# A change to a kernel

A Trainium2 kernel in raw Bass for eight cores. Each change is traced through the code before it is run; then its result is given, and at the end why.

## The inputs

From the reference program:

~~~python
kernel_name = 'mk_conv_seq_d2_conv_nchw256_258f44'
~~~

The reference program's inputs, by name, type and shape, before any split over the cores:

~~~text
x: float32 [4, 256, 64, 64]
L0_conv_theta_w: float32 [128, 256]
L0_conv_theta_b: float32 [128]
L0_conv_phi_w: float32 [128, 256]
L0_conv_phi_b: float32 [128]
L0_conv_g_w: float32 [128, 256]
L0_conv_g_b: float32 [128]
L0_conv_w_w: float32 [256, 128]
L0_conv_w_b: float32 [256]
L0_conv_gamma: float32 [256]
L0_conv_beta: float32 [256]
L1_conv_theta_w: float32 [32, 256]
L1_conv_theta_b: float32 [32]
L1_conv_phi_w: float32 [32, 256]
L1_conv_phi_b: float32 [32]
L1_conv_g_w: float32 [128, 256]
L1_conv_g_b: float32 [128]
L1_conv_out_w: float32 [256, 128]
L1_conv_out_b: float32 [256]
L1_conv_gamma: float32 [1]
~~~

## The kernel

This version passes the check below. Parts that the changes do not touch are left out, as marked.

~~~python
from contextlib import ExitStack
import concourse.bass as bass
from concourse import mybir
F32 = mybir.dt.float32
F32R = mybir.dt.float32r
ALU = mybir.AluOpType
ACT = mybir.ActivationFunctionType
AX = mybir.AxisListType
CORES = 8
P = 128
B, C, HW = 4, 256, 4096
W_IMG = 64
KT = C // P
CH = 512
NC = HW // CH
NP = B * NC
TL = CH // P
J = HW // 4
JC = J // P
NT = NC * B // CORES
D = C // 8
DV = C // 2
W1 = 2 * D + DV
PCH = CH // 4
NS = NT * TL
NE = NT * TL
AHEAD = 7
EARLY = 6
LAG = 2
PRING = 4
SLOTS = 2
BN_EPS = 1e-5
EXP_LN_SET = 6
XRING = 8
XTR = 6
X_LOADS = {20: 0, 22: 1, 24: 2, 26: 3, 27: 4, 28: 5, 30: 6, 31: 7}
X_SPLITS = {19: (0,), 21: (1,), 23: (2,), 27: (3,), 29: (4,), 30: (5,), 31: (6, 7)}
EARLY_CONSTS_FROM, LATE_CONSTS_FROM = 2, 16
FIRST_STAGE, STAGE_STEP = 1, 1
LEAD = 2
OWN_Y_EARLY = {30: 0, 31: 1}
LATE_SPLITS = 24
GPRING = 4
PROJECTED = "ttttttttgggggggg"
PROJECTIONS = [("tp" if kind == "t" else "g", PROJECTED[:i].count(kind)) for i, kind in enumerate(PROJECTED)]
WEIGHT_X_STEP = PROJECTIONS[PROJECTIONS.index(("tp", NC - 1)) + 1]
BANKS_P = 4
def shift_step(m):
    return TL * m + TL + 1 - AHEAD
def shift_of(s):
    return next((m for m in range(1, NT) if shift_step(m) == s), None)
W_GH, W_GL = 0, KT * DV
W_TA = W_GL + KT * DV
W_SET = W_TA + KT * P
XW = 2 * C + 2
SYMW = C + 2
GRAM_A, GRAM_B, GRAM_C = 0, 1, 2
S_VAR, S_RT, S_S, S_H, S_CW, S_D, S_FB, S_GB, S_BT, S_BG, S_RG, S_V, S_EPS, S_W = \
    0, 2, 4, 6, 8, 12, 14, 16, 18, 19, 20, 22, 24, 26
V_WB, V_GAM, V_BETA, V_BO, V_BTP, V_BG, V_G, V_BP, V_W = 0, 2, 4, 6, 8, 9, 10, 11, 12
SYM, TEE, KAY, ZEE, COV, STAGES = 0, 1, 2, 3, 4, 5
DVE_RESULTS = STAGES - 1
SIGNS = (1.0, 1.0, 1.0, -1.0, 1.0, -1.0 / B)
NX = len(SIGNS)
U_W = 2 * B + 1
COV_W = U_W + DV
ALL_W = COV_W + U_W + 2
def nonlocal_then_attention(nc, xT_in, x, wpT, wgtT, wtb, wwT, ww, w1T, woT, bgB, cols, eye, out):
    with ExitStack() as ctx:
        def sb(name, shape, dt=F32):
            return ctx.enter_context(nc.sbuf_tensor(name, shape, dt))
        def sem(name):
            return ctx.enter_context(nc.semaphore(name))
        with nc.sbuf_tensor("xl", [P, NC, 2, KT, CH], F32) as xl_t:
            pass
        with (nc.sbuf_tensor("expT", [P, PRING, 2, CH], F32) as expT,
              nc.sbuf_tensor("pT", [P, PRING, 2, 2, CH], F32R) as pT):
# ... lines 78 to 81 left out
        ident = sb("ident", [P, P])
# ... lines 83 to 90 left out
        hl = sb("hl", [P, 2, KT, SYMW])
        e_s, t1_s = sb("e", [P, KT, C]), sb("t1", [P, KT, DV])
        gb_s, k_s = sb("gb", [P, DV]), sb("k", [P, DV])
        st_s, z_s = sb("st", [P, DV + NX]), sb("z", [P, DV + NX + 1])
# ... lines 95 to 106 left out
        with (nc.sbuf_tensor("in_ring", [P, XRING, TL, C], F32) as xt_in,
              nc.sbuf_tensor("xT", [P, XTR, TL, XW], F32R) as xT_t):
# ... lines 109 to 114 left out
        oh, ol = sb("oh", [P, CH], F32R), sb("ol", [P, CH], F32R)
        ostage = sb("ostage", [P, KT, CH])
        y_t = sb("y", [P, NT, 2, CH], F32R)
        xadd = sb("xadd", [P, 2, KT, CH])
        nmax, den = sb("nmax", [P, 2, TL]), sb("den", [P, 2, TL])
        lnden, shift = sb("lnden", [P, TL]), sb("shift", [P, TL])
        shift_r, shift2 = sb("shift_r", [P, TL], F32R), sb("shift2", [P, TL, 2])
        psum = ctx.enter_context(nc.psum_tensor("psum", [P, 8, 512], F32))
        B_TP, B_STEP, B_O, B_Y = 4, 4, 6, 7
        def slot(e):
            o = 2 * (e % SLOTS)
            return psum[:, o:o + 2]
        def shift_bank(m):
            return psum[:, B_STEP] if m == 0 else psum[:, B_STEP + 1]
        xin = [sem(f"xin{i}") for i in range(XRING)]
        xin_first = [sem(f"xin_first{h}") for h in range(2)]
        consts, consts_late = sem("consts"), sem("consts_late")
        tr_hi, tr_lo = sem("tr_hi"), sem("tr_lo")
        ones_set, signs_set, biases_set = sem("ones_set"), sem("signs_set"), sem("biases_set")
        gram_mm, gram_hl, gram_ev = sem("gram_mm"), sem("gram_hl"), sem("gram_ev")
        mid_mm = sem("mid_mm")
        mid_ev = sem("mid_ev")
        bias_row_mm, bias_row_out, theta_mm, theta_out = sem("bias_row_mm"), sem("bias_row_out"), sem("theta_mm"), sem("theta_out")
        s_theta_mm, s_theta_out, z_out, z_cols = sem("s_theta_mm"), sem("s_theta_out"), sem("z_out"), sem("z_cols")
        own_mm, own_ev = sem("own_mm"), sem("own_ev")
        chain = sem("chain")
        var_mm = sem("var_mm")
        variance, root = sem("variance"), sem("root")
        d_ready, bias_mm, bias_ev = sem("d_ready"), sem("bias_mm"), sem("bias_ev")
        sw_ready, sww_ready = sem("sw_ready"), sem("sww_ready")
        w1_hi, w1_lo = sem("w1_hi"), sem("w1_lo")
# ... lines 146 to 155 left out
        th4 = [sem(f"th4_{i}") for i in range(NT)]
        phi_pool, phi_hi, phi_two, phi_lo = sem("phi_pool"), sem("phi_hi"), sem("phi_two"), sem("phi_lo")
        one_rows = sem("one_rows")
        g_mm, g_raw, g_bias = sem("g_mm"), sem("g_raw"), sem("g_bias")
        gt_mm, gt_hi, gt_lo = sem("gt_mm"), sem("gt_hi"), sem("gt_lo")
        e1_mm, mx, ex1, ln_done = sem("e1_mm"), sem("mx"), sem("ex1"), sem("ln_done")
        sh_all, sh_hi, sh_two = sem("sh_all"), sem("sh_hi"), sem("sh_two")
        sh_mm, sh_row = sem("sh_mm"), sem("sh_row")
        e2_mm, ex2, pt_hi, pt_lo = sem("e2_mm"), sem("ex2"), sem("pt_hi"), sem("pt_lo")
        pv_mm, o_hi, o_lo = sem("pv_mm"), sem("o_hi"), sem("o_lo")
        y_mm, y_ev, stored = sem("y_mm"), sem("y_ev"), [sem(f"stored{m}") for m in range(KT)]
        x_v = x.rearrange("(k p) n -> p k n", p=P)
        xT_v = xT_in.rearrange("b (c p t) k -> b c p t k", c=NC, p=P)
        out_v = out.rearrange("(k p) n -> p k n", p=P)
        def chunk_in(n):
            return 16 * (n // XRING + (n % XRING > 0))
        def half(h):
            return slice(h * TL // 2, (h + 1) * TL // 2)
        def xT_hi(n):
            return xT_t[:, n % XTR, :, 0:C]
        def xT_lo(n):
            return xT_t[:, n % XTR, :, C + 2:XW]
        def gram_bank(b, which):
            return psum[:, 2 + 3 * (b % 2) + which]
        def xs(p):
            return xs_t[:, p]
        def xl(p):
            return xl_t[:, p, 1]
        def smc(off, n=1, parts=P):
            return sm[0:parts, off:off + n]
        def wk(off, n):
            return wset[:, off:off + KT * n].rearrange("p (k n) -> p k n", k=KT)
        def bank(kind, p):
            return B_TP + PROJECTIONS.index((kind, p)) % BANKS_P
        def tp_bank(p):
            return bank("tp", p)
        def g_at(i):
            return PROJECTIONS[i][1] if 0 <= i < len(PROJECTIONS) and PROJECTIONS[i][0] == "g" else None
        def blocks_at(i):
            return [e for e in range(EARLY) if i == len(PROJECTIONS) - EARLY + e]
        def g_bank(p):
            return bank("g", p)
        def y_bank(t, m):
            return m if t == NT - 1 else B_Y
        def pooled(ap):
            return ap.rearrange("p (r i c j) -> p r c i j", i=2, j=2, c=W_IMG // 2)
        def pool_grid(ap):
            return ap.rearrange("p (r c) -> p r c", c=W_IMG // 2)
        early_consts = ((vc[:], cols), (wpT_s[:], wpT), (wtb_s[:], wtb), (ident[:], eye), (wgtT_s[:], wgtT), (bgB_s[:], bgB))
        late_consts = ((wwT_s[:], wwT), (ww_s[:, :, 0:DV], ww), (w1T_s[:], w1T), (wo_s[:], woT))
        def stages_at(n):
            return [(b, stage) for b in range(B) for stage in range(STAGES) if NC * (b + 1) + FIRST_STAGE + STAGE_STEP * stage == n]
        def own_bank(t):
            return psum[:, (4, 2, 3, 5)[t]]
        covu_flat = covu[:].rearrange("p s c -> p (s c)")
        def u_at(b):
            return covu[:, :, 2 * b:2 * b + 3]
        block = ctx.enter_context(nc.Block())
        @block.sync
        def _(sp):
            for n in range(NP):
                b, c = divmod(n, NC)
                if n >= XRING:
                    sp.wait_ge(tr_lo, n - XRING + 2)
                if n == 0:
                    for h in range(2):
                        sp.dma_start(xt_in[:, 0, half(h)], xT_v[0, 0][:, half(h)]).then_inc(xin_first[h], 16)
                else:
                    sp.dma_start(xt_in[:, n % XRING], xT_v[b, c]).then_inc(xin[n % XRING], 16)
                if 0 <= n - EARLY_CONSTS_FROM < len(early_consts):
                    sp.dma_start(*early_consts[n - EARLY_CONSTS_FROM]).then_inc(consts, 16)
                if 0 <= n - LATE_CONSTS_FROM < len(late_consts):
                    sp.dma_start(*late_consts[n - LATE_CONSTS_FROM]).then_inc(consts_late, 16)
                if n in X_LOADS:
                    p = X_LOADS[n]
                    sp.dma_start(xl(p), x_v[:, :, p * CH:(p + 1) * CH]).then_inc(xst[p], 16)
            for m in range(NT):
                sp.wait_ge(th_hi, m + 1)
                sp.dma_start(theta4[2 * D:3 * D, m].bitcast(F32), theta4[0:D, m].bitcast(F32)).then_inc(th4[m], 16)
            def load_xadd(t):
                sp.dma_start(xadd[:, t % 2], x_v[:, :, t * CH:(t + 1) * CH]).then_inc(xadd_in[t % 2], 16)
            load_xadd(0)
            load_xadd(1)
            for t in range(NT):
                for m in range(KT):
                    sp.wait_ge(y_ev, KT * t + m + 1)
                    sp.dma_start(out_v[:, m, t * CH:(t + 1) * CH], ostage[:, m]).then_inc(stored[m], 16)
                if t + 2 < NT:
                    load_xadd(t + 2)
            for m in range(KT):
                sp.wait_ge(stored[m], 16 * NT)
        @block.gpsimd
        def _(pool):
            nc.gpsimd.memset(xT_t[:, :, :, C:C + 2].bitcast(F32), 1.0).then_inc(ones_set, 1)
            nc.gpsimd.memset(smc(S_EPS), BN_EPS)
            for i, sign in enumerate(SIGNS):
                nc.gpsimd.memset(signs[:, i:i + 1], sign)
                ins = nc.gpsimd.memset(theta_bias[:, i:i + 1], sign if i % 3 else 0.0)
            nc.gpsimd.memset(offs[:], 0.0).then_inc(signs_set, 1)
            pool.wait_ge(signs_set, 1)
            pool.wait_ge(consts, 16 * len(early_consts))
            nc.gpsimd.tensor_copy(z_s[:, DV + NX:DV + NX + 1], wtb_s[:, C:C + 1])
            nc.gpsimd.tensor_scalar(theta_bias[:], theta_bias[:], wtb_s[:, C:C + 1], None, ALU.mult).then_inc(biases_set, 1)
            pool.wait_ge(biases_set, 1)
            for b in range(B):
                pool.wait_ge(s_theta_out, b + 1)
                nc.gpsimd.tensor_tensor(z_s[:, DV:DV + NX], st_s[:, DV:DV + NX], theta_bias[:], ALU.add).then_inc(z_cols, 1)
            pool.wait_ge(gram_mm, NP)
            pool.wait_ge(tr_lo, NP + 1)
            pool.wait_ge(z_cols, B)
            nc.gpsimd.memset(phi4[3 * D:3 * D + 2].bitcast(F32), 1.0).then_inc(one_rows, 1)
            pool.wait_ge(one_rows, 1)
            def keys_out(p):
                part = slice(p * PCH, (p + 1) * PCH)
                pool.wait_ge(phi_hi, p + 1)
                nc.gpsimd.tensor_scalar(phi4[0:D, part], phib[D:2 * D, p % 2], 1.0, 1.0, ALU.mult, ALU.mult).then_inc(phi_two, 1)
                pool.wait_ge(phi_two, p + 1)
                nc.gpsimd.tensor_tensor(phi4[2 * D:3 * D, part], phib[D:2 * D, p % 2], phi4[D:2 * D, part], ALU.subtract).then_inc(phi_lo, 1)
                pool.wait_ge(phi_lo, p + 1)
            for p in range(NC):
                keys_out(p)
            def probs_hi(s):
                pool.wait_ge(ex2, 2 * (s + 1))
                if s >= PRING:
                    pool.wait_ge(pv_mm, s - PRING + 1)
                nc.gpsimd.tensor_scalar(pT[:, s % PRING, 0], expT[:, s % PRING], 1.0, 1.0, ALU.mult, ALU.mult).then_inc(pt_hi, 1)
            for s in range(NS):
                probs_hi(s)
        @block.scalar
        def _(act):
            def gram_out(b):
                act.wait_ge(gram_mm, NC * (b + 1))
                if b >= 2:
                    act.wait_ge(mid_ev, DVE_RESULTS * (b - 2) + 1)
                for m in range(KT):
                    ins = nc.scalar.activation(hl[:, b % 2, m], gram_bank(b, (GRAM_A, GRAM_B)[m])[:, 0:SYMW], ACT.Copy, scale=1.0 / HW)
                ins.then_inc(gram_hl, 1)
            def image_out(b, stage):
                if stage == SYM:
                    act.wait_ge(bias_row_mm, b + 1)
                    nc.scalar.copy(gb_s[:], psum[:, 1, C:C + P]).then_inc(bias_row_out, 1)
                elif stage == TEE:
                    act.wait_ge(theta_mm, b + 1)
                    nc.scalar.copy(r_s[:, :, 0:DV], psum[:, 0, 0:C].rearrange("p (k n) -> p k n", k=KT)).then_inc(theta_out, 1)
                elif stage == KAY:
                    act.wait_ge(s_theta_mm, b + 1)
                    if b >= 1:
                        act.wait_ge(z_cols, b)
                    nc.scalar.copy(st_s[:], psum[:, 0, C:C + P + NX]).then_inc(s_theta_out, 1)
                elif stage == ZEE:
                    act.wait_ge(mid_mm, STAGES * b + ZEE + 1)
                    nc.scalar.copy(z_s[:, 0:DV], psum[:, 1, 0:DV]).then_inc(z_out, 1)
            def own_v_out():
                act.wait_ge(own_mm, 1)
                nc.scalar.copy(vt_hi[:], psum[:, 1, 0:C].rearrange("p (k n) -> p k n", k=KT)).then_inc(vt_high, 1)
                nc.scalar.copy(v_s[:], psum[:, 1, C:2 * C]).then_inc(own_ev, 1)
            def own_a_out():
                act.wait_ge(own_mm, 2)
                nc.scalar.copy(a_s[:], psum[:, 1].rearrange("p (k n) -> p k n", k=KT)).then_inc(own_ev, 1)
            def own_y_hi(t):
                act.wait_ge(vx_mm, t + 1)
                nc.scalar.copy(y_t[:, t, 0], own_bank(t)).then_inc(vx_hi, 1)
            def split_hi(p):
                act.wait_ge(xst[p], 16)
                nc.scalar.copy(xs(p)[:, 0], xl(p)).then_inc(xs_hi, 1)
            for n in range(NP):
                if n == 0:
                    for h in range(2):
                        act.wait_ge(xin_first[h], 16)
                        nc.scalar.copy(xT_hi(0)[:, half(h)], xt_in[:, 0, half(h)]).then_inc(tr_hi, 1)
                    continue
                act.wait_ge(xin[n % XRING], chunk_in(n))
                if n >= XTR:
                    act.wait_ge(gram_mm, n - XTR + 1)
                nc.scalar.copy(xT_hi(n), xt_in[:, n % XRING]).then_inc(tr_hi, 1)
                if n % NC == FIRST_STAGE and n > NC:
                    gram_out(n // NC - 1)
                for b, stage in stages_at(n - LEAD):
                    image_out(b, stage)
                    if (b, stage) == (0, COV):
                        own_v_out()
                    if (b, stage) == (1, COV):
                        own_a_out()
                if n == LATE_SPLITS:
                    act.wait_ge(consts_late, 16 * len(late_consts))
                    nc.scalar.copy(w1_parts[:, :, 0:2 * D], w1T_s[:, :, DV:W1]).then_inc(w1_hi, 1)
                for p in X_SPLITS.get(n, ()):
                    split_hi(p)
# ... lines 344 to 355 left out
            act.wait_ge(wy_mm, 1)
            nc.scalar.copy(wy_parts[:, 0:2 * D], psum[:, 1, 448:448 + 2 * D]).then_inc(wy_hi, 1)
            def weight_tp_hi():
                act.wait_ge(w_sum, 1)
                nc.scalar.copy(wk(W_TA, P)[:, :, 0:2 * D], w32[:, :, DV:W1]).then_inc(w_hi, 1)
            def weight_g_hi():
                act.wait_ge(w_sum, 2)
                nc.scalar.copy(wk(W_GH, DV), w32[:, :, 0:DV]).then_inc(w_hi, 1)
            def scaled_w():
                for m in range(KT):
                    ins = nc.scalar.activation(sww_s[:, m], ww_s[:, m, 0:DV], ACT.Copy, scale=smc(S_S + m))
                ins.then_inc(sww_ready, 1)
            def theta_hi(p):
                act.wait_ge(th_mm, p + 1)
                if p == 0:
                    act.wait_ge(bias_ev, 1)
                nc.scalar.activation(theta4[0:D, p], psum[0:D, tp_bank(p)], ACT.Identity, bias=smc(S_BT, 1, D)).then_inc(th_hi, 1)
            def phi_hi_out(p):
                act.wait_ge(phi_pool, p + 1)
                if p >= 2:
                    act.wait_ge(phi_lo, p - 1)
                for place in (phib[D:2 * D, p % 2], phi4[D:2 * D, p * PCH:(p + 1) * PCH]):
                    ins = nc.scalar.activation(place, phip[D:2 * D, p % 2], ACT.Identity, bias=sm[D:2 * D, S_BT:S_BT + 1])
                ins.then_inc(phi_hi, 1)
            def bias_g(p):
                act.wait_ge(g_raw, p + 1)
                if p == 0:
                    act.wait_ge(bias_ev, 2)
                if p >= GPRING:
                    act.wait_ge(gt_mm, p - GPRING + 1)
                nc.scalar.activation(gpool[:, p % GPRING], graw[:, p % 2], ACT.Identity, bias=smc(S_BG)).then_inc(g_bias, 1)
            def turned_g_hi(p):
                act.wait_ge(gt_mm, p + 1)
                nc.scalar.copy(gT[:, 0, p], psum[:, g_bank(p), 0:P]).then_inc(gt_hi, 1)
            def exponent1(e):
                m, r = divmod(e, TL)
                act.wait_ge(mx, e + 1)
                if r == 0 and m >= 2:
                    act.wait_ge(ln_done, m - 1)
                nc.scalar.activation(slot(e), slot(e), ACT.Exp, bias=nmax[:, m % 2, r:r + 1],
                                     accum_out=den[:, m % 2, r:r + 1]).then_inc(ex1, 1)
                if r == TL - 1:
                    act.wait_ge(ex1, e + 1)
                    if m >= 1:
                        act.wait_ge(sh_all, m)
                    nc.scalar.activation(lnden[:], den[:, m % 2], ACT.Ln).then_inc(ln_done, 1)
            def shift_row(m):
                act.wait_ge(sh_mm, m + 1)
                nc.scalar.copy(theta4[3 * D:3 * D + 2, m], shift_bank(m)[0:2]).then_inc(sh_row, 1)
            def exponent2(s):
                if s >= PRING:
                    act.wait_ge(pt_lo, s - PRING + 1)
                for jj in range(2):
                    act.wait_ge(e2_mm, 2 * s + jj + 1)
                    nc.scalar.activation(expT[:, s % PRING, jj], psum[:, B_STEP + jj], ACT.Exp).then_inc(ex2, 1)
            def attn_hi(t):
                act.wait_ge(pv_mm, TL * (t + 1))
                if t >= 1:
                    act.wait_ge(y_mm, KT * t)
                nc.scalar.copy(oh[:], psum[:, B_O]).then_inc(o_hi, 1)
            def weight_x_hi():
                act.wait_ge(wx_mm, 1)
                nc.scalar.copy(wxh[:], psum[:, 2, 0:C]).then_inc(wx_hi, 1)
            for i, (kind, p) in enumerate(PROJECTIONS):
                if kind == "tp" and p < NT:
                    theta_hi(p)
                if i >= 1 and PROJECTIONS[i - 1][0] == "tp":
                    phi_hi_out(PROJECTIONS[i - 1][1])
                if kind == "tp":
# ... lines 425 to 428 left out
                    if p == NT:
                        scaled_w()
                else:
                    bias_g(p)
                if (kind, p) == WEIGHT_X_STEP:
# ... lines 434 to 443 left out
            for s in range(NS + LAG + 1):
                t, q = divmod(s - LAG, TL)
                if q == 0 and 1 <= t <= NT:
                    attn_hi(t - 1)
                if s < NS:
                    exponent2(s)
                if s + AHEAD - 1 < NE:
                    exponent1(s + AHEAD - 1)
                if shift_of(s) is not None:
                    shift_row(shift_of(s))
        @block.tensor
        def _(pe):
            def split_product(o, wh, wl, vh, vl, start, stop):
                nc.tensor.matmul(o, wh, vh, start=start, stop=False)
                nc.tensor.matmul(o, wl, vh, start=False, stop=False)
                return nc.tensor.matmul(o, wh, vl, start=False, stop=stop)
            def gram(n):
                b, c = divmod(n, NC)
                if n > 0:
                    pe.wait_ge(tr_lo, n + 2)
                else:
                    pe.wait_ge(ones_set, 1)
                if c == 0 and b >= 2:
                    pe.wait_ge(gram_ev, b - 1)
                for t in range(TL):
                    if n == 0 and t % (TL // 2) == 0:
                        pe.wait_ge(tr_lo, t // (TL // 2) + 1)
                    first, last = c == 0 and t == 0, c == NC - 1 and t == TL - 1
                    own = xT_t[:, n % XTR, t]
                    low = own[:, C + 2:XW]
                    nc.tensor.matmul(gram_bank(b, GRAM_C)[:, 0:SYMW], own[:, 0:P], own[:, 0:SYMW], start=first, stop=last)
                    nc.tensor.matmul(gram_bank(b, GRAM_A)[:, 0:SYMW], low[:, 0:P], own[:, 0:SYMW], start=first, stop=False)
                    nc.tensor.matmul(gram_bank(b, GRAM_B)[:, 0:SYMW], low[:, P:2 * P], own[:, 0:SYMW], start=first, stop=last)
                    ins = nc.tensor.matmul(gram_bank(b, GRAM_A)[:, SYMW:SYMW + P + 2], own[:, P:2 * P], own[:, P:SYMW], start=False, stop=last)
                ins.then_inc(gram_mm, 1)
            def image_product(b, stage):
                if stage == SYM:
                    pe.wait_ge(gram_hl, b + 1)
                    if b >= 1:
                        pe.wait_ge(mid_ev, DVE_RESULTS * b)
                    for m, k in ((0, 0), (0, 1), (1, 1)):
                        nc.tensor.transpose(psum[:, 0, m * C + k * P:m * C + (k + 1) * P], hl[:, b % 2, k, m * P:(m + 1) * P], ident[:])
                    pe.wait_ge(gram_ev, b + 1)
                    nc.tensor.transpose(psum[:, 0, C:C + P], s1[:, b % 2, 0, P:2 * P], ident[:]).then_inc(mid_mm, 1)
                    if b == 1:
                        pe.wait_ge(vt_parts, 1)
                    if 1 <= b <= 2:
                        pe.wait_ge(own_ev, b)
                    for k in range(KT):
                        nc.tensor.matmul(psum[:, 1, C:C + P], s1[:, b % 2, k, C:C + 1].to_broadcast([P, P]), wgtT_s[:, k, 0:DV],
                                         start=(k == 0), stop=False)
                    nc.tensor.matmul(psum[:, 1, C:C + P], ident[:], bgB_s[:], start=False, stop=True).then_inc(bias_row_mm, 1)
                elif stage == TEE:
                    pe.wait_ge(bias_row_out, b + 1)
                    pe.wait_ge(mid_ev, DVE_RESULTS * b + 1)
                    for m in range(KT):
                        for k in range(KT):
                            ins = nc.tensor.matmul(psum[:, 1, m * P:(m + 1) * P], e_s[:, k, m * P:(m + 1) * P], wgtT_s[:, k, 0:DV],
                                                   start=(k == 0), stop=(k == KT - 1))
                    ins.then_inc(mid_mm, 1)
                    for m in range(KT):
                        for k in range(KT):
                            ins = nc.tensor.matmul(psum[:, 0, m * P:(m + 1) * P], e_s[:, k, m * P:(m + 1) * P], wgtT_s[:, k, DV:C],
                                                   start=(k == 0), stop=(k == KT - 1))
                    ins.then_inc(theta_mm, 1)
                elif stage == KAY:
                    pe.wait_ge(mid_ev, DVE_RESULTS * b + 2)
                    for k in range(KT):
                        ins = nc.tensor.matmul(psum[:, 1, 3 * P:4 * P], wpT_s[:, k], t1_s[:, k], start=(k == 0), stop=(k == KT - 1))
                    ins.then_inc(mid_mm, 1)
                    pe.wait_ge(theta_out, b + 1)
                    for k in range(KT):
                        ins = nc.tensor.matmul(psum[:, 0, C:C + P + NX], wgtT_s[:, k, DV:C], r_s[:, k], start=(k == 0), stop=(k == KT - 1))
                    ins.then_inc(s_theta_mm, 1)
                elif stage == ZEE:
                    pe.wait_ge(s_theta_out, b + 1)
                    pe.wait_ge(mid_ev, DVE_RESULTS * b + 3)
                    nc.tensor.matmul(psum[:, 1, 0:P], st_s[:, 0:DV], k_s[:], start=True, stop=True).then_inc(mid_mm, 1)
                else:
                    pe.wait_ge(z_cols, b + 1)
                    pe.wait_ge(z_out, b + 1)
                    if b == 0:
                        pe.wait_ge(biases_set, 1)
                    nc.tensor.matmul(psum[:, 0, 0:P + NX + 1], k_s[:], z_s[:], start=True, stop=True).then_inc(mid_mm, 1)
            def own_v():
                for m in range(KT):
                    nc.tensor.matmul(psum[:, 1, m * P:(m + 1) * P], wtb_s[:, m * P:(m + 1) * P], k_s[:], start=True, stop=True)
                nc.tensor.matmul(psum[:, 1, C:2 * C], k_s[:], wtb_s[:, 0:C], start=True, stop=True).then_inc(own_mm, 1)
            def own_a():
                pe.wait_ge(consts_late, 16 * len(late_consts))
                for m in range(KT):
                    ins = nc.tensor.matmul(psum[:, 1, m * C:(m + 1) * C], wwT_s[:, m * P:(m + 1) * P], v_s[:], start=True, stop=True)
                ins.then_inc(own_mm, 1)
            def own_y(t):
                pe.wait_ge(xs_lo, t + 1)
                pe.wait_ge(vt_parts, 1)
                for k in range(KT):
                    ins = split_product(own_bank(t), vt_hi[:, k], vt_lo[:, k], xs(t)[:, 0, k], xs(t)[:, 1, k], k == 0, k == KT - 1)
                ins.then_inc(vx_mm, 1)
            for n in range(NP):
                gram(n)
                for b, stage in stages_at(n):
                    image_product(b, stage)
                    if (b, stage) == (0, COV):
                        own_v()
                    if (b, stage) == (1, COV):
                        own_a()
                if n in OWN_Y_EARLY:
                    own_y(OWN_Y_EARLY[n])
            def project_first(p, k):
                if p == 0 and k == 0:
                    pe.wait_ge(w1_lo, 1)
                if p <= 1 and k == 0:
                    pe.wait_ge(vx_lo, 1 if p == 0 else NT)
                w = w1_parts[:, k]
                split_product(psum[0:2 * D, tp_bank(p)], w[:, 0:2 * D], w[:, 2 * D:4 * D], xs(p)[:, 0, k], xs(p)[:, 1, k], k == 0, False)
# ... lines 560 to 571 left out
            for m in range(KT):
                ins = nc.tensor.matmul(psum[:, 0, m * C:m * C + ALL_W], wwT_s[:, m * P:(m + 1) * P], covu_flat[:, 0:ALL_W],
                                       start=True, stop=True)
            ins.then_inc(var_mm, 1)
            for part in first_parts:
                project_first(*part)
            def weight_product(at, cols):
                for m in range(KT):
                    for k in range(KT):
                        ins = nc.tensor.matmul(psum[:, at, m * W1 + cols.start:m * W1 + cols.stop], a_s[:, k, m * P:(m + 1) * P],
                                               sw1_s[:, k, cols], start=(k == 0), stop=(k == KT - 1))
                ins.then_inc(w_mm, 1)
# ... lines 584 to 594 left out
            def bias_g_product():
                for k in range(KT):
                    ins = nc.tensor.matmul(psum[:, 1, P:P + 1], w1T_s[:, k, 0:DV], smc(S_D + k), start=(k == 0), stop=(k == KT - 1))
                ins.then_inc(bias_mm, 1)
            def project_second(p):
                if p == 0:
                    pe.wait_ge(wy_lo, 1)
                split_product(psum[0:2 * D, tp_bank(p)], wy_parts[:, 0:2 * D], wy_parts[:, 2 * D:4 * D], y_t[:, p, 0], y_t[:, p, 1],
                              False, True).then_inc(th_mm, 1)
            def project_theta(p):
                pe.wait_ge(xs_lo, p + 1)
                if p == NT:
                    pe.wait_ge(w_lo, 1)
                x_p = xs(p)
                for k in range(KT):
                    w = wk(W_TA, P)[:, k]
                    ins = split_product(psum[0:2 * D, tp_bank(p)], w[:, 0:2 * D], w[:, 2 * D:4 * D], x_p[:, 0, k], x_p[:, 1, k],
                                        k == 0, k == KT - 1)
                ins.then_inc(th_mm, 1)
            def project_g(p):
                if p == 0:
                    pe.wait_ge(w_lo, 2)
                pe.wait_ge(xs_lo, p + 1)
                x_p = xs(p)
                for k in range(KT):
                    ins = split_product(psum[:, g_bank(p)], wk(W_GH, DV)[:, k], wk(W_GL, DV)[:, k], x_p[:, 0, k], x_p[:, 1, k],
                                        k == 0, k == KT - 1)
                ins.then_inc(g_mm, 1)
            def turn_g(p):
                pe.wait_ge(g_bias, p + 1)
                nc.tensor.transpose(psum[:, g_bank(p), 0:P], gpool[:, p % GPRING], ident[:]).then_inc(gt_mm, 1)
            def weight_x_product():
                pe.wait_ge(sww_ready, 1)
                for k in range(KT):
                    ins = nc.tensor.transpose(psum[:, 2, k * P:(k + 1) * P], sww_s[:, k], ident[:])
                ins.then_inc(wx_mm, 1)
            def energies1(e):
                m, r = divmod(e, TL)
                if r == 0:
                    pe.wait_ge(th4[m], 16)
# ... lines 635 to 645 left out
            def turn_shift(m):
                pe.wait_ge(sh_two, m + 1)
                if m == 0:
                    pe.wait_ge(gt_lo, PROJECTIONS[-BANKS_P][1] + 1)
                else:
                    pe.wait_ge(ex2, 2 * (shift_step(m) + 1))
                for r in range(TL):
                    ins = nc.tensor.transpose(shift_bank(m)[0:2, r * P:(r + 1) * P], shift2[:, r], ident[:])
                ins.then_inc(sh_mm, 1)
            def energies2(s):
# ... lines 656 to 661 left out
                for jj in range(2):
# ... lines 663 to 666 left out
                    nc.tensor.matmul(psum[:, B_STEP + jj], phi4[0:3 * D + 2, (2 * q + jj) * P:(2 * q + jj + 1) * P],
                                     theta4[0:3 * D + 2, t], start=True, stop=True).then_inc(e2_mm, 1)
            def attend(s):
                t, q = divmod(s, TL)
# ... lines 671 to 681 left out
            def x1_part(t, m):
                if t == 0 and m == 0:
                    pe.wait_ge(wx_lo, 1)
                    pe.wait_ge(gt_lo, NC)
                if t == NT - 1:
                    pe.wait_ge(ex1, NE)
                    pe.wait_ge(sh_row, NT)
                elif KT * t + m >= 1:
                    pe.wait_ge(y_ev, KT * t + m)
                part = slice(m * P, (m + 1) * P)
                split_product(psum[:, y_bank(t, m)], wxh[:, part], wxl[:, part], y_t[:, t, 0], y_t[:, t, 1], True, False)
            def convolve(t, m):
                pe.wait_ge(o_lo, t + 1)
                if t == 0 and m == 0:
                    pe.wait_ge(wo_done, 1)
                split_product(psum[:, y_bank(t, m)], woh[:, m * P:(m + 1) * P], wol[:, m * P:(m + 1) * P], oh[:], ol[:],
                              False, True).then_inc(y_mm, 1)
            for i, (kind, p) in enumerate(PROJECTIONS):
                if i >= BANKS_P:
# ... lines 701 to 726 left out
            for s in range(NS + LAG + 2):
                t, q = divmod(s - LAG, TL)
                if s < NS:
                    energies2(s)
                if s + AHEAD < NE:
                    energies1(s + AHEAD)
                if s == 0:
                    x1_part(0, 0)
                if q == 0 and 2 <= t < NT:
                    x1_part(t - 1, 0)
                if s == NS - 2:
# ... lines 738 to 741 left out
                if shift_of(s) is not None:
                    turn_shift(shift_of(s))
                if q == 0 and 1 <= t <= NT:
                    convolve(t - 1, 0)
                if q == 1 and 1 <= t <= NT:
                    if t < NT:
                        x1_part(t - 1, 1)
                    convolve(t - 1, 1)
        @block.vector
        def _(dve):
            tt, ts, stt, cp = nc.vector.tensor_tensor, nc.vector.tensor_scalar, nc.vector.scalar_tensor_tensor, nc.vector.tensor_copy
            steps = [0]
            def then(ins):
                steps[0] += 1
                ins.then_inc(chain, 1)
                dve.wait_ge(chain, steps[0])
            def gram_sum(b):
                dve.wait_ge(gram_hl, b + 1)
                s, low = s1[:, b % 2], hl[:, b % 2]
                stt(s[:, 0], gram_bank(b, GRAM_C)[:, 0:SYMW], 1.0 / HW, low[:, 0], ALU.mult, ALU.add)
                stt(s[:, 1, P:SYMW], gram_bank(b, GRAM_A)[:, SYMW:SYMW + P + 2], 1.0 / HW, low[:, 1, P:SYMW], ALU.mult, ALU.add)
                cp(s[:, 1, 0:P], low[:, 1, 0:P]).then_inc(gram_ev, 1)
                if b == 0:
                    dve.wait_ge(signs_set, 1)
                dve.wait_ge(gram_ev, b + 1)
                for k in range(KT):
                    ts(r_s[:, k, DV:DV + NX], signs[:], s[:, k, C:C + 1], None, ALU.mult)
            def image_result(b, stage):
# ... lines 770 to 773 left out
                if stage == SYM:
                    ins = tt(e_s[:], psum[:, 0].rearrange("p (k n) -> p k n", k=KT), s1[:, b % 2, :, 0:C], ALU.add)
                elif stage == TEE:
                    for m in range(KT):
                        ins = stt(t1_s[:, m], bgB_s[:], mean[:, m], psum[:, 1, m * P:(m + 1) * P], ALU.mult, ALU.add)
                elif stage == KAY:
                    dve.wait_ge(bias_row_out, b + 1)
                    ins = stt(k_s[:], gb_s[:], vc[:, V_BP:V_BP + 1], psum[:, 1, 3 * P:4 * P], ALU.mult, ALU.add)
                else:
                    columns = psum[:, 0, P:P + NX].rearrange("p (s c) -> p s c", s=2)
                    if b == 0:
                        cp(covu[:, 1, U_W:U_W + 2], psum[:, 0, P + 1:P + NX + 1:NX - 1])
                        then(tt(u_at(0), columns, offs[:], ALU.add))
                        ins = cp(covu[:, 0, U_W:COV_W], psum[:, 0, 0:P])
                    else:
                        tt(u_at(b), columns, offs[:], ALU.add).then_inc(chain, 1)
                        steps[0] += 1
                        ins = tt(covu[:, 0, U_W:COV_W], psum[:, 0, 0:P], covu[:, 0, U_W:COV_W], ALU.add)
                ins.then_inc(mid_ev, 1)
                if stage == COV and b == 0:
                    ts(minus_own[:], covu[:, :, 2], -1.0, None, ALU.mult)
                    then(ts(offs[:, :, 1:3], covu[:, :, 1:3], -1.0, None, ALU.mult))
                    then(nc.vector.memset(covu[:, :, 1], 0.0))
                elif stage == COV and b < B - 1:
                    dve.wait_ge(chain, steps[0])
                    then(tt(offs[:, :, 2], covu[:, :, 2 * b + 2], minus_own[:], ALU.add))
            def own_v_lo():
                dve.wait_ge(vt_high, 1)
                dve.wait_ge(own_ev, 1)
                tt(vt_lo[:], psum[:, 1, 0:C].rearrange("p (k n) -> p k n", k=KT), vt_hi[:], ALU.subtract).then_inc(vt_parts, 1)
            def split_x(p):
                dve.wait_ge(xs_hi, p + 1)
                tt(xs(p)[:, 1], xl(p), xs(p)[:, 0], ALU.subtract).then_inc(xs_lo, 1)
            for n in range(NP):
                b, c = divmod(n, NC)
                if n == 0:
                    for h in range(2):
                        dve.wait_ge(tr_hi, h + 1)
                        tt(xT_lo(0)[:, half(h)], xt_in[:, 0, half(h)], xT_hi(0)[:, half(h)], ALU.subtract).then_inc(tr_lo, 1)
                    continue
                dve.wait_ge(tr_hi, n + 2)
                tt(xT_lo(n), xt_in[:, n % XRING], xT_hi(n), ALU.subtract).then_inc(tr_lo, 1)
                if b >= 1 and c == FIRST_STAGE:
                    gram_sum(b - 1)
                for done, stage in stages_at(n - LEAD):
                    image_result(done, stage)
                    if (done, stage) == (0, COV):
                        own_v_lo()
                if n == LATE_SPLITS:
                    dve.wait_ge(consts_late, 16 * len(late_consts))
                    then(ts(gwo[:], wo_s[:], vc[:, V_G:V_G + 1], None, ALU.mult))
                    then(cp(woh[:], gwo[:]))
                    tt(wol[:], gwo[:], woh[:], ALU.subtract).then_inc(wo_done, 1)
                    dve.wait_ge(w1_hi, 1)
                    tt(w1_parts[:, :, 2 * D:4 * D], w1T_s[:, :, DV:W1], w1_parts[:, :, 0:2 * D], ALU.subtract).then_inc(w1_lo, 1)
                for p in X_SPLITS.get(n, ()):
                    split_x(p)
            def own_y_lo(t):
                dve.wait_ge(vx_hi, t + 1)
                tt(y_t[:, t, 1], own_bank(t), y_t[:, t, 0], ALU.subtract).then_inc(vx_lo, 1)
            own_y_lo(0)
            gram_sum(B - 1)
# ... lines 836 to 855 left out
            then(ins)
            then(tt(smc(S_D, KT), cw[:, :, 1], cw[:, :, 0], ALU.subtract))
            then(stt(smc(S_D, KT), products[:, :, U_W - 1], -1.0 / B, smc(S_D, KT), ALU.mult, ALU.add))
            dve.wait_ge(root, 1)
            then(nc.vector.reciprocal(r, smc(S_RT, KT)))
            tt(smc(S_RG, KT), r, vc[:, V_GAM:V_GAM + KT], ALU.mult)
            then(stt(h, r, -0.5, r, ALU.mult, ALU.mult))
            then(tt(h, h, v, ALU.mult))
            then(stt(r, h, 1.5, smc(S_RG, KT), ALU.add, ALU.mult))
            for cols in (slice(DV, W1), slice(0, DV)):
# ... lines 866 to 868 left out
            dve.wait_ge(wy_hi, 1)
            tt(wy_parts[:, 2 * D:4 * D], psum[:, 1, 448:448 + 2 * D], wy_parts[:, 0:2 * D], ALU.subtract).then_inc(wy_lo, 1)
            then(tt(smc(S_D, KT), smc(S_D, KT), smc(S_S, KT), ALU.mult))
            tt(smc(S_D, KT), smc(S_D, KT), vc[:, V_BETA:V_BETA + KT], ALU.add).then_inc(d_ready, 1)
            dve.wait_ge(bias_mm, 1)
            ts(smc(S_BT, 1, 2 * D), psum[0:2 * D, 0, 500:501], vc[0:2 * D, V_BTP:V_BTP + 1], None, ALU.add).then_inc(bias_ev, 1)
            def weight_sum(i, cols):
                dve.wait_ge(w_mm, i + 1)
                o = psum[:, 2 + i, 0:KT * W1].rearrange("p (k n) -> p k n", k=KT)
                tt(w32[:, :, cols], o[:, :, cols], w1T_s[:, :, cols], ALU.add).then_inc(w_sum, 1)
            def weight_tp_lo():
                dve.wait_ge(w_hi, 1)
                tt(wk(W_TA, P)[:, :, 2 * D:4 * D], w32[:, :, DV:W1], wk(W_TA, P)[:, :, 0:2 * D], ALU.subtract).then_inc(w_lo, 1)
            def weight_g_lo():
                dve.wait_ge(w_hi, 2)
                tt(wk(W_GL, DV), w32[:, :, 0:DV], wk(W_GH, DV), ALU.subtract).then_inc(w_lo, 1)
                dve.wait_ge(bias_mm, 2)
                ts(smc(S_BG), psum[:, 1, P:P + 1], vc[:, V_BG:V_BG + 1], None, ALU.add).then_inc(bias_ev, 1)
            def output_bias():
                then(ts(smc(S_GB, KT), vc[:, V_BO:V_BO + KT], vc[:, V_G:V_G + 1], None, ALU.mult))
                tt(smc(S_FB, KT), smc(S_D, KT), smc(S_GB, KT), ALU.add)
            def weight_x_lo():
                dve.wait_ge(wx_hi, 1)
                tt(wxl[:], psum[:, 2, 0:C], wxh[:], ALU.subtract).then_inc(wx_lo, 1)
            def y_out(t, m):
                dve.wait_ge(y_mm, KT * t + m + 1)
                dve.wait_ge(xadd_in[t % 2], 16 * (t // 2 + 1))
                if t >= 1:
                    dve.wait_ge(stored[m], 16 * t)
                stt(ostage[:, m], psum[:, y_bank(t, m)], smc(S_FB + m), xadd[:, t % 2, m], ALU.add, ALU.add).then_inc(y_ev, 1)
            def theta_lo(p):
                dve.wait_ge(th_hi, p + 1)
                stt(theta4[D:2 * D, p], psum[0:D, tp_bank(p)], smc(S_BT, 1, D), theta4[0:D, p], ALU.add, ALU.subtract).then_inc(th_lo, 1)
            def pool_phi(p):
                dve.wait_ge(th_mm, p + 1)
                if p >= 2:
                    dve.wait_ge(phi_hi, p - 1)
                nc.vector.tensor_reduce(pool_grid(phip[D:2 * D, p % 2]), pooled(psum[D:2 * D, tp_bank(p)]), AX.XY, ALU.max).then_inc(phi_pool, 1)
            def pool_g(p):
                dve.wait_ge(g_mm, p + 1)
                if p >= 2:
                    dve.wait_ge(g_bias, p - 1)
                nc.vector.tensor_reduce(pool_grid(graw[:, p % 2]), pooled(psum[:, g_bank(p)]), AX.XY, ALU.max).then_inc(g_raw, 1)
            def split_g(p):
                dve.wait_ge(gt_hi, p + 1)
                tt(gT[:, 1, p], psum[:, g_bank(p), 0:P], gT[:, 0, p], ALU.subtract).then_inc(gt_lo, 1)
            def row_max(e):
                m, r = divmod(e, TL)
                dve.wait_ge(e1_mm, e + 1)
                if m >= 2 and r == 0:
                    dve.wait_ge(ex1, TL * (m - 1))
                    dve.wait_ge(sh_all, m - 1)
                nc.vector.tensor_reduce(nmax[:, m % 2, r:r + 1], slot(e), AX.XY, ALU.max, negate=True).then_inc(mx, 1)
            def make_shift(m):
                dve.wait_ge(ln_done, m + 1)
                tt(shift[:], nmax[:, m % 2], lnden[:], ALU.subtract).then_inc(sh_all, 1)
                dve.wait_ge(sh_all, m + 1)
                cp(shift_r[:], shift[:]).then_inc(sh_hi, 1)
                dve.wait_ge(sh_hi, m + 1)
                if m >= 1:
                    dve.wait_ge(sh_mm, m)
                cp(shift2[:, :, 0], shift_r[:])
                tt(shift2[:, :, 1], shift[:], shift_r[:], ALU.subtract).then_inc(sh_two, 1)
            def probs_lo(s):
                dve.wait_ge(pt_hi, s + 1)
                tt(pT[:, s % PRING, 1], expT[:, s % PRING], pT[:, s % PRING, 0], ALU.subtract).then_inc(pt_lo, 1)
            def attn_lo(t):
                dve.wait_ge(o_hi, t + 1)
                tt(ol[:], psum[:, B_O], oh[:], ALU.subtract).then_inc(o_lo, 1)
            for i, (kind, p) in enumerate(PROJECTIONS):
                if g_at(i - 3) is not None:
# ... lines 940 to 979 left out
def kernel(**inputs):
# ... lines 981 to 983 left out
    def a(name):
        return np.asarray(inputs[name])
    def tiles(w):
        return np.ascontiguousarray(w.reshape(KT, P, -1).transpose(1, 0, 2))
    def col(v):
        return tiles(v.reshape(-1, 1)).reshape(P, KT) if v.size == C else v.reshape(-1, 1)
    xin = a("x").reshape(B, C, HW)
# ... lines 991 to 1012 left out
    for core in range(CORES):
        image, half = divmod(core, halves)
# ... lines 1015 to 1021 left out
    args = [nc.dram_tensor("in_" + n, v.shape, mybir.dt.from_np(v.dtype), kind="ExternalInput").ap() for n, v in maps[0].items()]
    out = nc.dram_tensor("out_y", (C, HW // halves), F32, kind="ExternalOutput").ap()
# ... lines 1024 to 1028 left out
~~~

## The check

Each version is built for the chip and then run in the instruction-level simulator with its race detector on. The run must end, and the outputs must be finite and agree with the reference within bounds. A version can fail by a data race, a semaphore race, a deadlock, NaN or inf, wrong values, a read of memory that it has not written, or a refusal by the build. The simulator fills memory that was never written with NaN and refuses most reads of bytes that still belong to an earlier tile. The race detector takes semaphore waits and drains, with what follows from them, as order. Queue order serves between TensorE's matmuls and transposes, except in the row-tile case below; on another engine it does not order a compute instruction's write after an earlier compute instruction's read, whatever the distance. It also counts as data races, when nothing orders them, two engines on one PSUM bank and 32-partition quadrant, reads included; two matmuls from different row tiles of one tiling mode into one bank and quadrant; and two Pool instructions in which different Q7 cores both read or both write the same 16 partitions, the cores being counted from each operand's start partition. A wait on an engine's compute instruction covers its earlier compute instructions. Most reads of SBUF or PSUM bytes last written under another tensor's name are refused, padding included.

## Change 1, to the kernel above

~~~diff
--- before.py
+++ after.py
@@ -35,7 +35,10 @@
 XTR = 6
 X_LOADS = {20: 0, 22: 1, 24: 2, 26: 3, 27: 4, 28: 5, 30: 6, 31: 7}
 X_SPLITS = {19: (0,), 21: (1,), 23: (2,), 27: (3,), 29: (4,), 30: (5,), 31: (6, 7)}
-EARLY_CONSTS_FROM, LATE_CONSTS_FROM = 2, 16
+EARLY_CONSTS_FROM, LATE_CONSTS_FROM = 6, 16
+HALVED = 2
+PACED = 6
+WARM = 2
 FIRST_STAGE, STAGE_STEP = 1, 1
 LEAD = 2
 OWN_Y_EARLY = {30: 0, 31: 1}
@@ -127,7 +130,8 @@
         def shift_bank(m):
             return psum[:, B_STEP] if m == 0 else psum[:, B_STEP + 1]
         xin = [sem(f"xin{i}") for i in range(XRING)]
-        xin_first = [sem(f"xin_first{h}") for h in range(2)]
+        xin_first = [[sem(f"xin_first{n}_{h}") for h in range(2)] for n in range(HALVED)]
+        warm_set = sem("warm_set")
         consts, consts_late = sem("consts"), sem("consts_late")
         tr_hi, tr_lo = sem("tr_hi"), sem("tr_lo")
         ones_set, signs_set, biases_set = sem("ones_set"), sem("signs_set"), sem("biases_set")
@@ -168,7 +172,15 @@
         xT_v = xT_in.rearrange("b (c p t) k -> b c p t k", c=NC, p=P)
         out_v = out.rearrange("(k p) n -> p k n", p=P)
         def chunk_in(n):
-            return 16 * (n // XRING + (n % XRING > 0))
+            return 16 * (n // XRING + (n % XRING >= HALVED))
+        def wait_chunk(engine, n):
+            if n < HALVED:
+                for h in range(2):
+                    engine.wait_ge(xin_first[n][h], 16)
+            else:
+                engine.wait_ge(xin[n % XRING], chunk_in(n))
+        def split_through(n):
+            return n + 1 + min(n + 1, HALVED)
         def half(h):
             return slice(h * TL // 2, (h + 1) * TL // 2)
         def xT_hi(n):
@@ -216,10 +228,12 @@
             for n in range(NP):
                 b, c = divmod(n, NC)
                 if n >= XRING:
-                    sp.wait_ge(tr_lo, n - XRING + 2)
-                if n == 0:
+                    sp.wait_ge(tr_lo, split_through(n - XRING))
+                elif 2 <= n < PACED:
+                    wait_chunk(sp, n - 2)
+                if n < HALVED:
                     for h in range(2):
-                        sp.dma_start(xt_in[:, 0, half(h)], xT_v[0, 0][:, half(h)]).then_inc(xin_first[h], 16)
+                        sp.dma_start(xt_in[:, n, half(h)], xT_v[0, n][:, half(h)]).then_inc(xin_first[n][h], 16)
                 else:
                     sp.dma_start(xt_in[:, n % XRING], xT_v[b, c]).then_inc(xin[n % XRING], 16)
                 if 0 <= n - EARLY_CONSTS_FROM < len(early_consts):
@@ -247,6 +261,7 @@
         @block.gpsimd
         def _(pool):
             nc.gpsimd.memset(xT_t[:, :, :, C:C + 2].bitcast(F32), 1.0).then_inc(ones_set, 1)
+            nc.gpsimd.memset(e_s[:], 1.0).then_inc(warm_set, 1)
             nc.gpsimd.memset(smc(S_EPS), BN_EPS)
             for i, sign in enumerate(SIGNS):
                 nc.gpsimd.memset(signs[:, i:i + 1], sign)
@@ -261,7 +276,7 @@
                 pool.wait_ge(s_theta_out, b + 1)
                 nc.gpsimd.tensor_tensor(z_s[:, DV:DV + NX], st_s[:, DV:DV + NX], theta_bias[:], ALU.add).then_inc(z_cols, 1)
             pool.wait_ge(gram_mm, NP)
-            pool.wait_ge(tr_lo, NP + 1)
+            pool.wait_ge(tr_lo, split_through(NP - 1))
             pool.wait_ge(z_cols, B)
             nc.gpsimd.memset(phi4[3 * D:3 * D + 2].bitcast(F32), 1.0).then_inc(one_rows, 1)
             pool.wait_ge(one_rows, 1)
@@ -319,10 +334,10 @@
                 act.wait_ge(xst[p], 16)
                 nc.scalar.copy(xs(p)[:, 0], xl(p)).then_inc(xs_hi, 1)
             for n in range(NP):
-                if n == 0:
+                if n < HALVED:
                     for h in range(2):
-                        act.wait_ge(xin_first[h], 16)
-                        nc.scalar.copy(xT_hi(0)[:, half(h)], xt_in[:, 0, half(h)]).then_inc(tr_hi, 1)
+                        act.wait_ge(xin_first[n][h], 16)
+                        nc.scalar.copy(xT_hi(n)[:, half(h)], xt_in[:, n, half(h)]).then_inc(tr_hi, 1)
                     continue
                 act.wait_ge(xin[n % XRING], chunk_in(n))
                 if n >= XTR:
@@ -459,15 +474,15 @@
                 return nc.tensor.matmul(o, wh, vl, start=False, stop=stop)
             def gram(n):
                 b, c = divmod(n, NC)
-                if n > 0:
-                    pe.wait_ge(tr_lo, n + 2)
-                else:
+                if n >= HALVED:
+                    pe.wait_ge(tr_lo, split_through(n))
+                elif n == 0:
                     pe.wait_ge(ones_set, 1)
                 if c == 0 and b >= 2:
                     pe.wait_ge(gram_ev, b - 1)
                 for t in range(TL):
-                    if n == 0 and t % (TL // 2) == 0:
-                        pe.wait_ge(tr_lo, t // (TL // 2) + 1)
+                    if n < HALVED and t % (TL // 2) == 0:
+                        pe.wait_ge(tr_lo, 2 * n + t // (TL // 2) + 1)
                     first, last = c == 0 and t == 0, c == NC - 1 and t == TL - 1
                     own = xT_t[:, n % XTR, t]
                     low = own[:, C + 2:XW]
@@ -540,6 +555,9 @@
                 for k in range(KT):
                     ins = split_product(own_bank(t), vt_hi[:, k], vt_lo[:, k], xs(t)[:, 0, k], xs(t)[:, 1, k], k == 0, k == KT - 1)
                 ins.then_inc(vx_mm, 1)
+            pe.wait_ge(warm_set, 1)
+            for _ in range(WARM):
+                nc.tensor.matmul(psum[:, 0], e_s[:, 0, 0:P], e_s[:].rearrange("p k n -> p (k n)"), start=True, stop=True)
             for n in range(NP):
                 gram(n)
                 for b, stage in stages_at(n):
@@ -806,12 +824,12 @@
                 tt(xs(p)[:, 1], xl(p), xs(p)[:, 0], ALU.subtract).then_inc(xs_lo, 1)
             for n in range(NP):
                 b, c = divmod(n, NC)
-                if n == 0:
+                if n < HALVED:
                     for h in range(2):
-                        dve.wait_ge(tr_hi, h + 1)
-                        tt(xT_lo(0)[:, half(h)], xt_in[:, 0, half(h)], xT_hi(0)[:, half(h)], ALU.subtract).then_inc(tr_lo, 1)
+                        dve.wait_ge(tr_hi, 2 * n + h + 1)
+                        tt(xT_lo(n)[:, half(h)], xt_in[:, n, half(h)], xT_hi(n)[:, half(h)], ALU.subtract).then_inc(tr_lo, 1)
                     continue
-                dve.wait_ge(tr_hi, n + 2)
+                dve.wait_ge(tr_hi, split_through(n))
                 tt(xT_lo(n), xt_in[:, n % XRING], xT_hi(n), ALU.subtract).then_inc(tr_lo, 1)
                 if b >= 1 and c == FIRST_STAGE:
                     gram_sum(b - 1)
~~~

### Trace

1. The diff, hunk by hunk.
   - Constants: `EARLY_CONSTS_FROM` goes from 2 to 6; new `HALVED = 2`, `PACED = 6`, `WARM = 2`.
   - Semaphores: `xin_first` becomes two pairs; `warm_set` is new.
   - Helpers: `chunk_in` is altered; `wait_chunk` and `split_through` are new.
   - SP: ring waits renumbered, pacing waits for n = 2..5, chunk 1 loaded in halves, six early constants moved.
   - Pool: `memset(e_s[:], 1.0)` added; one `tr_lo` wait renumbered.
   - ACT: chunk 1 copied in halves.
   - PE: `gram` waits renumbered; two warm matmuls into PSUM bank 0.
   - DVE: chunk 1 split in halves; `tr_hi` waits renumbered.

2. Are the `tr_hi` and `tr_lo` counts right? Chunks 0 and 1 give two increments each and later chunks one. After chunk 0 the count is 2, after chunk 1 it is 4, after chunk 2 it is 5, after chunk 31 it is 34. `split_through(n)` is n+1+min(n+1, 2): 2, 4, 5, ..., 34. DVE waits `2 * n + h + 1`, which is 1, 2, 3, 4. PE in `gram(1)` waits 3 at t = 0 and 4 at t = 2. The pool wait becomes 34, where it was 33. All agree.

3. Are the `xin` counts right? `xin[0]` and `xin[1]` get nothing for chunks 0 and 1, and their first increment is for chunks 8 and 9. `chunk_in(8)` = 16*(1+0) = 16, and `chunk_in(9)` = 16. `chunk_in(2)` = 16, `chunk_in(10)` = 32, `chunk_in(31)` = 16*(3+1) = 64, the fourth load of that slot. These hold.

4. Could pacing hang SP? At n = 2 SP waits both halves of chunk 0, at n = 3 both halves of chunk 1, at n = 4 `xin[2]` >= 16, at n = 5 `xin[3]` >= 16. Each DMA was issued two trips earlier. The next increment of `xin[2]` comes from chunk 10, which SP issues after its own wait and after `tr_lo` >= 5, so no second increment can meet the first wait. No hang and no semaphore race here.

5. Is slot 1 reused safely? Chunk 9 is issued after `tr_lo` >= `split_through(1)` = 4, so both DVE splits of chunk 1 are done. Each of those waited for its ACT copy through `tr_hi`. The `continue` at n = 1 on ACT and DVE skips nothing: the `gram_out` and `gram_sum` conditions are false at n = 1, `stages_at(-1)` is empty, and `X_SPLITS` has no key 1.

6. Are the warm matmuls sound? `e_s` is [128, 2, 256] fp32: stationary operand [128, 128], moving operand [128, 512], output one full bank of 512 fp32. Pool writes all of `e_s` before `warm_set`, and PE waits `warm_set` >= 1. The memset sits ahead of Pool's wait on `consts`, so the later constants cannot block it. Bank 0 is next written by PE transposes in `SYM`; the grams use banks 2 to 7. TensorE matmuls complete in program order. DVE overwrites `e_s` in `image_result(0, SYM)`; its lines 770 to 773 are left out, but DVE has by then waited `gram_hl`, which follows `gram_mm` and so the earlier warm matmuls. That closes the new operand.

7. What did moving the early constants do? SP issues chunk n first, then `early_consts[n - EARLY_CONSTS_FROM]`. Before, they followed chunks 2..7: `cols` at 2, `wpT` 3, `wtb` 4, `ident` 5, `wgtT` 6, `bgB` 7. Now `cols` follows chunk 6, `wpT` 7, `wtb` 8, `ident` 9, `wgtT` 10, `bgB` 11.

8. Who reads them first? `stages_at(9)` contains (0, SYM), since 8*1 + 1 = 9. After `gram(9)` PE runs `nc.tensor.transpose(psum[:, 0, ...], hl[...], ident[:])`, then matmuls with `wgtT_s` and with `ident[:], bgB_s[:]`. All of this is in the PE queue before `gram(10)`.

9. Does any wait put those DMAs before that read? The candidates on PE:
   - `gram(9)` waits `tr_lo` >= `split_through(9)` = 12, which leads to DVE's chunk 9, ACT's chunk 9, and `xin[1]` >= 16, the DMA of chunk 9.
   - `pe.wait_ge(gram_hl, 1)`: ACT does `gram_out(0)` at n = 9 straight after copying chunk 9, waiting only `gram_mm` >= 8.
   - `pe.wait_ge(gram_ev, 1)`: DVE does `gram_sum(0)` at n = 9; the increment precedes its `signs_set` wait.
   - `warm_set` and `ones_set` come from Pool before `pool.wait_ge(consts, 16 * len(early_consts))`.
   - `biases_set` and `z_cols`, which do follow Pool's `consts` wait, are awaited by PE only in `COV`, at n = 13.

   No wait on `consts` stands in this path.

10. How was the old order carried, then? Chunk 9's completion was behind all six constants on SP's queue, since the last followed chunk 7; under the check a wait on a later transfer of the same queue covers an earlier load if the later one runs on every DMA engine the load used. That cover was already weak on silicon: the Trainium skill's page "DMA: Bandwidth & Descriptors" says completion is not FIFO per issuing engine. The check's rule would carry it.

11. Does that cover survive? Chunk 9 is now issued before `ident` (same trip, next instruction), before `wgtT` (trip 10) and before `bgB` (trip 11). A wait on chunk 9 covers only `cols`, `wpT` and `wtb`. The DMA writes of `ident`, `wgtT_s` and `bgB_s` have no order with PE's reads at n = 9. DVE and ACT cannot help, because neither has waited on chunk 10 before signalling `gram_ev` and `gram_hl`.

12. Could it show as NaN instead? If `ident` or `bgB_s` has not landed, PE reads unwritten SBUF. That depends on DMA timing: SP may run up to eight chunks ahead, so the constants may have landed or not. The missing order holds on either schedule.

13. Weighing: counts, pacing, slots and warm matmuls close. The fault is the constant shift: `ident` is first, then `wgtT_s` and `bgB_s`, read in `SYM` of image 0 without an ordering wait. The expected first failure is a data race in SBUF between SP's constant DMAs and TensorE; unwritten reads are the schedule-dependent second possibility.

Verdict before the run: it fails with a data race (chance of passing: 10 in 100).

### Result

The version failed with a data race.

~~~text
RaceCondition: Single-core race (core 0)
READ(ident) without proper synchronization with prior op WRITE(ident) that updates consts to 64, but this READ only waited on consts >= 48. The prior op is SDMA packets on HWDGE queue of SP (qSPDynamicHW) engines 0,1,2,3,4,5,6,7,8,9,10,11,12,13,14,15 (#15 on engine 0).
Prior Instruction I-75 :  SP DMACopy out=[dt.float32@ident_set:[[128, 128], [1, 128]]] in=[dt.float32@in_eye_set:[[128, 128], [1, 128]]] queue=qSPDynamicHW mode=Copy oob_is_err=True cce_op=AluOpType.bypass single_packet=False ant_dge_precooked=True  update:S[consts]+=16
Current Instruction I-868 :  PE Matmult wait:S[gram_hl]>=1 out=[dt.float32@psum_set:[[4096, 128], [1, 128]]] in=[dt.float32@ident_set:[[128, 128], [1, 128]], dt.float32@hl_set:[[1032, 128], [1, 128]]] start_tensor_calc=True stop_tensor_calc=True is_transpose=True tile_size=(128, 128) tile_position=(0, 0) 
~~~

## Trying a fix

Steps 8 to 11 found it. The write is `ident`, fourth constant (16*4 = 64); chunk 9 lies behind three, hence `consts >= 48`. `EARLY_CONSTS_FROM = 6` set it off. PE's `SYM` of image 0 needs all six, also for `wgtT_s` and `bgB_s`: a wait for 96 before its first transpose.

~~~diff
--- before.py
+++ after.py
@@ -494,4 +494,6 @@
             def image_product(b, stage):
                 if stage == SYM:
+                    if b == 0:
+                        pe.wait_ge(consts, 16 * len(early_consts))
                     pe.wait_ge(gram_hl, b + 1)
                     if b >= 1:
~~~

The count 96 is final, so all six constants land before PE reads any, and DVE's later reads likely follow through `mid_mm`. The new risk is a deadlock: SP issues `bgB` at n = 11 after `tr_lo` >= 6, which needs only chunk 3 split, while PE has finished `gram(9)`, so it closes. Pacing and warm matmuls were traced sound. What remains is a fault in lines left out, such as a constant read by DVE without that order. Chance of passing: 90 in 100.

The patched version passed the check.

The pass confirms the cause and that nothing deadlocks in the simulator; the patched version was not run on a chip. The patch cures the fault and keeps the later loads, pacing, halved chunk and warm matmuls. It gives up an overlap: `SYM` of image 0 now waits for `bgB` too, although its first transposes read `ident` and not `bgB_s`. The forecast's remark on DVE and `mid_mm` guessed at left-out lines. Its sentence that `SYM` of image 0 needs all six constants is not right: on TensorE that stage reads three, `ident`, `wgtT_s` and `bgB_s`. The count is 96 because `bgB` is the sixth load on the shared semaphore `consts`.

## Why change 1 failed

In the check, a read of a loaded buffer is ordered by a wait on that load's semaphore, or by a wait on a later transfer of the same queue that runs on every DMA engine the load used. With the old value 2, all six constants preceded chunk 9, and that coverage alone protected the reads of `SYM`.

A chip could be harmed: nothing holds the read until the DMA lands. The older coverage may have held on silicon: the Trainium skill's page "DMA: Bandwidth & Descriptors" says that an SDMA engine's semaphore increment lands only after that engine's earlier writes, and chunk 9 spans 128 partitions, so it likely uses all 16 engines.

The trace in hindsight. The verdict was right, and by the right cause. Steps 7 to 11 decided it, and they hold on the fault: they place `ident` behind chunk 9, find no `consts` wait on TensorE's path, and count three covered constants.

Step 10 overreaches in calling the old cover weak on silicon. The page's example is a later transfer on one engine, while chunk 9 likely posts its count from all 16, each after its earlier writes. The verdict does not rest on that remark.

The result settles which read is reported first, `ident` in the `SYM` transpose, and that it is reported as a race and not as the unwritten read of step 12. Step 6 notes left-out lines but closes on the printed `gram_hl` chain. The patched version's pass supports the closures of steps 2 to 6 in the simulator, as no other fault showed behind the first. It agrees with step 11 on `wgtT_s` and `bgB_s` as well, since the wait asks for all six constants, though no run tested those two reads alone.

To carry over. When DMA loads are moved later on a queue, find each first reader and ask whether it waits on the load's own semaphore for the full count, or was only covered by a later transfer that is now issued before it.
